# A change to a kernel

A Trainium2 kernel in Tile for eight cores. Each change is traced through the code before it is run; then its result is given, and at the end why.

## The inputs

From the reference program:

~~~python
kernel_name = 'mk_recurrent_d1_jaxref_r8_89405d'
_drawn_inputs = setup_float32
def setup_float32(seed: int=0):
    np.random.seed(seed)
    _w = jnp.asarray
    def _L0_attn_setup():
        import jax, jax.numpy as jnp
        import numpy as np
        D = 128
        H = 16
        DH = D // H
        key = jax.random.key(0)
        ks = jax.random.split(key, 7)
        s = 0.02
        return {'z': jax.random.normal(ks[0], (8, 128, D), dtype=jnp.float32), 'ln_w': jnp.ones((D,), dtype=jnp.float32), 'ln_b': jnp.zeros((D,), dtype=jnp.float32), 'W_qkv': jax.random.normal(ks[1], (D, 3 * D), dtype=jnp.float32) * s, 'b_qkv': jnp.zeros((3 * D,), dtype=jnp.float32), 'W_proj': jax.random.normal(ks[2], (D, D), dtype=jnp.float32) * s, 'b_proj': jnp.zeros((D,), dtype=jnp.float32)}
    _L0_attn_in = _L0_attn_setup()
    def _L0_ffn_setup():
        import jax, jax.numpy as jnp
        import numpy as np
        from jax import lax
        D = 128
        H = 512
        E = 8
        TOPK = 2
        key = jax.random.key(0)
        ks = jax.random.split(key, 7)
        s = 0.02
        return {'x': jax.random.normal(ks[0], (2, 256, D), dtype=jnp.float32), 'W1': jax.random.normal(ks[1], (E, D, H), dtype=jnp.float32) * s, 'b1': jnp.zeros((E, H), dtype=jnp.float32), 'W2': jax.random.normal(ks[2], (E, H, D), dtype=jnp.float32) * s, 'b2': jnp.zeros((E, D), dtype=jnp.float32), 'Wr': jax.random.normal(ks[3], (D, E), dtype=jnp.float32) * s, 'br': jnp.zeros((E,), dtype=jnp.float32)}
    _L0_ffn_in = _L0_ffn_setup()
    _d = {'L0_attn_z': _L0_attn_in['z'], 'L0_attn_ln_w': _L0_attn_in['ln_w'], 'L0_attn_ln_b': _L0_attn_in['ln_b'], 'L0_attn_W_qkv': _L0_attn_in['W_qkv'], 'L0_attn_b_qkv': _L0_attn_in['b_qkv'], 'L0_attn_W_proj': _L0_attn_in['W_proj'], 'L0_attn_b_proj': _L0_attn_in['b_proj'], 'L0_ffn_W1': _L0_ffn_in['W1'], 'L0_ffn_b1': _L0_ffn_in['b1'], 'L0_ffn_W2': _L0_ffn_in['W2'], 'L0_ffn_b2': _L0_ffn_in['b2'], 'L0_ffn_Wr': _L0_ffn_in['Wr'], 'L0_ffn_br': _L0_ffn_in['br']}
    _x0 = _d['L0_attn_z']
    _d['L0_attn_z'] = jax.random.normal(jax.random.fold_in(jax.random.key(0), 1), (4, 1024, 128), dtype=_x0.dtype)
    del _x0
    return _d
def setup_float32(seed=0):
    import zlib
    import numpy as np
    out = dict(_drawn_inputs(seed))
    spreads = {'L0_attn_ln_w': (1.0, 0.6),
     'L0_attn_ln_b': (0.0, 0.8),
     'L0_attn_b_qkv': (0.0, 0.8),
     'L0_attn_b_proj': (0.0, 0.8),
     'L0_ffn_b1': (0.0, 0.8),
     'L0_ffn_b2': (0.0, 0.1),
     'L0_ffn_br': (0.0, 0.1)}
    factors = {'L0_attn_W_qkv': 8.0, 'L0_attn_W_proj': 8.0, 'L0_ffn_W1': 2.961, 'L0_ffn_W2': 2.671}
    for name, (base, spread) in spreads.items():
        noise = np.random.default_rng([zlib.crc32(name.encode()), seed]).standard_normal(out[name].shape)
        drawn = base * np.exp(spread * noise) if base else spread * noise
        out[name] = jnp.asarray(drawn.astype(out[name].dtype))
    for name, factor in factors.items():
        out[name] = (out[name] * factor).astype(out[name].dtype)
    return out
def setup_inputs():
    return {k: jnp.asarray(v).astype(jnp.bfloat16) for k, v in setup_float32(0).items()}
~~~

## The kernel

This version passes the check below. Lines that stand in the diff are not repeated here, as marked.

~~~python
# ... lines 1 to 4 stand in the diff
from concourse.libnrt import (
    PhysicalAddress,
    get_dma_mask_from_physical,
    logical_to_physical_core_id,
# ... lines 9 to 15 stand in the diff
AX = mybir.AxisListType
P = 128
D = 128
H = 16
DH = 8
E = 8
HID = 512
EPS = 1e-5
LOG2E = 1.4426950408889634
QSCALE = 128.0 * LOG2E / math.sqrt(DH)
EXP_SCALE = math.log(2.0) / 128.0
DEN_LO = 1e-30
DEN_HI = 1e30
def input_shard_spec():
# ... lines 30 to 60 stand in the diff
    bv = const.tile([P, 1], BF16, name="bv")
# ... lines 62 to 323 stand in the diff
            r = arm.logical % 8
            phys = logical_to_physical_core_id(arm.logical - r, arm.node_id_4, trn_type="TRN2")
            pa = PhysicalAddress.from_phys(phys)
            if r == 0:
                cc.wait_entry_barrier(synchronizes=[every[:]])
                cc.wait_inc(cc.sems[0], 7 * 8, acquire=[every[:]])
            else:
                mask = get_dma_mask_from_physical(arm.pa.phys, phys)
                m8 = 0
                for b in range(16):
                    if mask >> b & 1 and bin(m8).count("1") < 8:
                        m8 |= 1 << b
                cc.remote_dma(every[:, r - 1], mine[:], remote_sem=cc.sems[0], pid=pa.pnc, routing_id=pa.rid,
                              dma_engine_mask=m8)
    ov = out.rearrange("b s d -> (b s) d").rearrange("(r p n) d -> p r n d", r=8, p=P, n=4)
    with tc.If(nc.sync.snap(pid) == 0):
        nc.sync.dma_start(out=ov[:, 0], in_=mine[:])
        nc.sync.dma_start(out=ov[:, 1:8], in_=every[:])
    ctx.close()
~~~

## The check

Each version is built for the chip and then run in the instruction-level simulator with its race detector on. The run must end, and the outputs must be finite and agree with the reference within bounds. A version can fail by a data race, a semaphore race, a deadlock, NaN or inf, wrong values, a read of memory that it has not written, or a refusal by the build. The simulator fills memory that was never written with NaN and refuses most reads of bytes that still belong to an earlier tile. Tile gives a tile its slot at its first write; tiles of one tag take their slots in the order in which the code first writes them, while other ready work may be reordered; a deadlock over slots is found when the kernel is built. The race detector takes semaphore waits and drains, with what follows from them, as order. Queue order serves between TensorE's matmuls and transposes, except in the row-tile case below; on another engine it does not order a compute instruction's write after an earlier compute instruction's read, whatever the distance. It also counts as data races, when nothing orders them, two engines on one PSUM bank and 32-partition quadrant, reads included; two matmuls from different row tiles of one tiling mode into one bank and quadrant; and two Pool instructions in which different Q7 cores both read or both write the same 16 partitions, the cores being counted from each operand's start partition. A wait on an engine's compute instruction covers its earlier compute instructions. Most reads of SBUF or PSUM bytes last written under another tensor's name are refused, padding included.

## Change 1, to the kernel above

~~~diff
--- before.py
+++ after.py
@@ -1,4 +1,5 @@
 import math
+from contextlib import ExitStack
 import concourse.bass as bass
 import concourse.tile as tile
 from concourse import mybir
@@ -9,7 +10,6 @@
 )
 FP32 = mybir.dt.float32
 BF16 = mybir.dt.bfloat16
-I16 = mybir.dt.int16
 I32 = mybir.dt.int32
 ACT = mybir.ActivationFunctionType
 ALU = mybir.AluOpType
@@ -30,31 +30,25 @@
     return {"L0_attn_z": (("core_a", "core_b"), None, None)}
 def kernel(tc, ins, outs):
     nc = tc.nc
-    PE = mybir.EngineType.PE
     out = outs[0]
     z = ins["L0_attn_z"]
     pid = nc.sync.partition_id()
     half = nc.sync.snap(pid % 2)
     off_own = half * 512
     off_oth = 512 - half * 512
-    from contextlib import ExitStack
     ctx = ExitStack()
     const = ctx.enter_context(tc.tile_pool(name="const", bufs=1))
-    work = ctx.enter_context(tc.tile_pool(name="work", bufs=3))
+    work = ctx.enter_context(tc.tile_pool(name="work", bufs=2))
     ptp = ctx.enter_context(tc.tile_pool(name="ptp", bufs=6))
-    htp = ctx.enter_context(tc.tile_pool(name="htp", bufs=4))
+    htp = ctx.enter_context(tc.tile_pool(name="htp", bufs=6))
     psS = ctx.enter_context(tc.tile_pool(name="psS", bufs=3, space=bass.MemoryType.PSUM))
-    psA = ctx.enter_context(tc.tile_pool(name="psA", bufs=1, space=bass.MemoryType.PSUM))
-    psM = ctx.enter_context(tc.tile_pool(name="psM", bufs=1, space=bass.MemoryType.PSUM))
+    psA = ctx.enter_context(tc.tile_pool(name="psA", bufs=2, space=bass.MemoryType.PSUM))
     xall = const.tile([P, 8, D], BF16, name="xall")
-    nc.sync.dma_start(out=xall[:, 0:4, :], in_=z[0, bass.ds(off_own, 512), :].rearrange("(p n) d -> p n d", n=4))
-    nc.sync.dma_start(out=xall[:, 4:8, :], in_=z[0, bass.ds(off_oth, 512), :].rearrange("(p n) d -> p n d", n=4))
     w1 = const.tile([P, E, HID], BF16, name="w1")
     w2 = const.tile([P, E, 4, D], BF16, name="w2")
     wqkv = const.tile([P, 3 * D], BF16, name="wqkv")
     wp = const.tile([P, D], BF16, name="wp")
     wr = const.tile([P, E], BF16, name="wr")
-    b1 = const.tile([P, HID], BF16, name="b1")
     b2 = const.tile([E, D], BF16, name="b2")
     lnw = const.tile([P, 1], BF16, name="lnw")
     lnb = const.tile([P, 1], BF16, name="lnb")
@@ -62,262 +56,424 @@
     bqk = const.tile([1, 2 * D], BF16, name="bqk")
     bpb = const.tile([P, D], BF16, name="bpb")
     brb = const.tile([P, E], BF16, name="brb")
-    nc.vector.memset(b1[:], 0.0)
     W1 = ins["L0_ffn_W1"]
     W2 = ins["L0_ffn_W2"]
-    nc.gpsimd.dma_start(out=w1[:, 0:2, :], in_=W1[0:2].rearrange("e d h -> d e h"))
+    row = lambda ap: ap.rearrange("(o c) -> o c", o=1)
+    col = lambda ap: ap.rearrange("(p o) -> p o", o=1)
+    nc.sync.dma_start(out=xall[:, 0:4, :], in_=z[0, bass.ds(off_own, 512), :].rearrange("(p n) d -> p n d", n=4))
+    nc.sync.dma_start(out=xall[:, 4:8, :], in_=z[0, bass.ds(off_oth, 512), :].rearrange("(p n) d -> p n d", n=4))
+    nc.scalar.dma_start(out=w1[:, 0:2, :], in_=W1[0:2].rearrange("e d h -> d e h"))
+    nc.scalar.dma_start(out=lnw[:], in_=col(ins["L0_attn_ln_w"]))
+    nc.scalar.dma_start(out=lnb[:], in_=col(ins["L0_attn_ln_b"]))
     nc.sync.dma_start(out=wqkv[:], in_=ins["L0_attn_W_qkv"][:, :])
-    nc.sync.dma_start(out=b1[0:E, :], in_=ins["L0_ffn_b1"][:, :])
-    nc.scalar.dma_start(out=lnw[:], in_=ins["L0_attn_ln_w"].rearrange("(p o) -> p o", o=1))
-    nc.scalar.dma_start(out=lnb[:], in_=ins["L0_attn_ln_b"].rearrange("(p o) -> p o", o=1))
+    nc.sync.dma_start(out=wr[:], in_=ins["L0_ffn_Wr"][:, :])
+    nc.sync.dma_start(out=brb[:], in_=row(ins["L0_ffn_br"]).broadcast_to([P, E]))
+    nc.sync.dma_start(out=bqk[:], in_=row(ins["L0_attn_b_qkv"][0:2 * D]))
+    nc.sync.dma_start(out=w2[:, 0:4], in_=W2[0:4].rearrange("e (p c) d -> p e c d", c=4))
+    nc.sync.dma_start(out=w1[:, 5:8, :], in_=W1[5:8].rearrange("e d h -> d e h"))
+    nc.sync.dma_start(out=b2[:], in_=ins["L0_ffn_b2"][:, :])
+    nc.sync.dma_start(out=w2[:, 4:8], in_=W2[4:8].rearrange("e (p c) d -> p e c d", c=4))
+    nc.sync.dma_start(out=wp[:], in_=ins["L0_attn_W_proj"][:, :])
+    nc.sync.dma_start(out=bv[:], in_=col(ins["L0_attn_b_qkv"][2 * D:3 * D]))
+    nc.sync.dma_start(out=bpb[:], in_=row(ins["L0_attn_b_proj"]).broadcast_to([P, D]))
+    identf = const.tile([P, 64], FP32, name="identf")
+    ident = identf[:].bitcast(BF16)
+    nc.gpsimd.memset(identf[:], 0.0)
+    nc.gpsimd.affine_select(out=ident, in_=ident, compare_op=ALU.not_equal, fill=1.0,
+                            base=0, pattern=[[-1, P]], channel_multiplier=1)
+    b1f = const.tile([P, HID // 2], FP32, name="b1f")
+    b1 = b1f[:].bitcast(BF16)
+    nc.gpsimd.memset(b1f[:], 0.0)
+    nc.gpsimd.dma_start(out=b1[0:E, :], in_=ins["L0_ffn_b1"][:, :])
     nc.gpsimd.dma_start(out=w1[:, 2:5, :], in_=W1[2:5].rearrange("e d h -> d e h"))
-    nc.gpsimd.dma_start(out=w1[:, 5:8, :], in_=W1[5:8].rearrange("e d h -> d e h"))
-    nc.scalar.dma_start(out=bqk[:], in_=ins["L0_attn_b_qkv"][0:2 * D].rearrange("(o c) -> o c", o=1))
-    nc.sync.dma_start(out=wr[:], in_=ins["L0_ffn_Wr"][:, :])
-    nc.sync.dma_start(out=bv[:], in_=ins["L0_attn_b_qkv"][2 * D:3 * D].rearrange("(p o) -> p o", o=1))
-    nc.sync.dma_start(out=brb[:], in_=ins["L0_ffn_br"].rearrange("(o c) -> o c", o=1).broadcast_to([P, E]))
-    nc.gpsimd.dma_start(out=w2[:, 0:4], in_=W2[0:4].rearrange("e (p c) d -> p e c d", c=4))
-    nc.gpsimd.dma_start(out=w2[:, 4:8], in_=W2[4:8].rearrange("e (p c) d -> p e c d", c=4))
-    nc.sync.dma_start(out=wp[:], in_=ins["L0_attn_W_proj"][:, :])
-    nc.sync.dma_start(out=bpb[:], in_=ins["L0_attn_b_proj"].rearrange("(o c) -> o c", o=1).broadcast_to([P, D]))
-    nc.sync.dma_start(out=b2[:], in_=ins["L0_ffn_b2"][:, :])
-    ident = const.tile([P, P], BF16, name="ident")
-    nc.vector.memset(ident[:], 0.0)
-    nc.gpsimd.affine_select(out=ident[:], in_=ident[:], compare_op=ALU.not_equal, fill=1.0,
-                            base=0, pattern=[[-1, P]], channel_multiplier=1)
-    one = const.tile([1, 1], BF16, name="one")
-    nc.vector.memset(one[:], 1.0)
-    sel = const.tile([P, P], BF16, name="sel")
-    nc.vector.memset(sel[:], 0.0)
-    for j in range(4):
-        nc.vector.memset(sel[32 * j:32 * j + 8, 32 * j + 8:32 * j + 9], -0.5)
-    wqp = const.tile([P, 4, 4, 32], BF16, name="wqp")
-    wkp = const.tile([P, 4, 4, 32], BF16, name="wkp")
+    wqpf = const.tile([P, 256], FP32, name="wqpf")
+    wkpf = const.tile([P, 256], FP32, name="wkpf")
+    nc.gpsimd.memset(wqpf[:], 0.0)
+    nc.gpsimd.memset(wkpf[:], 0.0)
+    wqp = wqpf[:].bitcast(BF16).rearrange("p (g j r) -> p g j r", g=4, j=4)
+    wkp = wkpf[:].bitcast(BF16).rearrange("p (g j r) -> p g j r", g=4, j=4)
     bqp = const.tile([1, 4, 4, 32], BF16, name="bqp")
     bkp = const.tile([1, 4, 4, 32], BF16, name="bkp")
-    nc.gpsimd.memset(wqp[:], 0.0)
-    nc.gpsimd.memset(wkp[:], 0.0)
-    nc.vector.memset(bqp[:], 0.0)
-    nc.vector.memset(bkp[:], 0.0)
-    vaug = const.tile([P, 8, H, 9], BF16, name="vaug")
-    nc.gpsimd.memset(vaug[:], 1.0)
-    epsb = const.tile([P, 1], FP32, name="epsb")
+    nc.gpsimd.memset(bqp[:], 0.0)
+    nc.gpsimd.memset(bkp[:], 0.0)
+    nc.gpsimd.memset(bkp[:, :, :, 8:9], 1.0)
+    one = const.tile([1, 1], BF16, name="one")
+    nc.gpsimd.memset(one[:], 1.0)
+    onesb = const.tile([P, P], BF16, name="onesb")
+    nc.gpsimd.memset(onesb[:], 1.0)
+    nc.gpsimd.tensor_copy(wqp[:, :, :, 0:8], wqkv[:, 0:128].rearrange("p (g j r) -> p g j r", g=4, j=4))
+    nc.gpsimd.tensor_copy(wkp[:, :, :, 0:8], wqkv[:, 128:256].rearrange("p (g j r) -> p g j r", g=4, j=4))
+    nc.gpsimd.tensor_copy(bqp[:, :, :, 0:8], bqk[:, 0:128].rearrange("p (g j r) -> p g j r", g=4, j=4))
+    nc.gpsimd.tensor_copy(bkp[:, :, :, 0:8], bqk[:, 128:256].rearrange("p (g j r) -> p g j r", g=4, j=4))
+    vaugf = const.tile([P, 8 * H * 16], FP32, name="vaugf")
+    vaug = vaugf[:].bitcast(BF16).rearrange("p (c h r) -> p c h r", c=8, h=H)
+    nc.gpsimd.memset(vaugf[:], 0.0)
+    nc.gpsimd.memset(vaug[:, :, :, 8:9], 1.0)
+    self_ = const.tile([P, 64], FP32, name="self_")
+    sel = self_[:].bitcast(BF16)
+    nc.gpsimd.memset(self_[:], 0.0)
+    for j in range(4):
+        nc.gpsimd.memset(sel[32 * j:32 * j + 8, 32 * j + 8:32 * j + 9], -0.5)
+    sel18 = const.tile([P, 2, 9], BF16, name="sel18")
+    idq = ident.rearrange("p (jj ci r) -> p jj ci r", jj=2, ci=2)
+    nc.gpsimd.tensor_add(sel18[:], idq[:, :, 0, 0:9], idq[:, :, 1, 0:9])
     xn = const.tile([P, 4, D], BF16, name="xn")
     zp = const.tile([P, 8, D], BF16, name="zp")
     xnT = const.tile([P, 512], BF16, name="xnT")
     xT = const.tile([P, 512], BF16, name="xT")
     znT = const.tile([P, 1024], BF16, name="znT")
     lnw32 = const.tile([P, 2], FP32, name="lnw32")
-    nc.vector.tensor_copy(lnw32[:, 0:1], lnw[:])
-    nc.vector.tensor_copy(lnw32[:, 1:2], lnb[:])
-    mean_o = None
-    rst_o = None
-    for hf in range(2):
+    rst = const.tile([P, 2, 8], FP32, name="rst")
+    mean = const.tile([P, 8], FP32, name="mean")
+    def ln_stats(hf):
         bn = work.tile([P, 4, 6], FP32, name="bn", tag="bn")
         for n in range(4):
             nc.vector.bn_stats(out=bn[:, n, :], in_=xall[:, hf * 4 + n, :])
-        mean = const.tile([P, 4], FP32, name=f"mean{hf}")
+        m = mean[:, hf * 4:hf * 4 + 4]
         dif = work.tile([P, 4], FP32, name="dif", tag="dif")
         m2 = work.tile([P, 4], FP32, name="m2", tag="m2")
         var = work.tile([P, 4], FP32, name="var", tag="var")
-        nc.vector.tensor_add(mean[:], bn[:, :, 1], bn[:, :, 4])
+        vv = work.tile([P, 2, 4], FP32, name="vv", tag="vv")
         nc.vector.tensor_sub(dif[:], bn[:, :, 1], bn[:, :, 4])
-        nc.vector.tensor_scalar(out=mean[:], in0=mean[:], scalar1=0.5, scalar2=None, op0=ALU.mult)
         nc.vector.tensor_add(m2[:], bn[:, :, 2], bn[:, :, 5])
         nc.vector.scalar_tensor_tensor(out=dif[:], in0=dif[:], scalar=0.25, in1=dif[:], op0=ALU.mult, op1=ALU.mult)
         nc.vector.scalar_tensor_tensor(out=var[:], in0=m2[:], scalar=1.0 / D, in1=dif[:], op0=ALU.mult, op1=ALU.add)
-        vv = work.tile([P, 2, 4], FP32, name="vv", tag="vv")
         nc.vector.tensor_scalar(out=vv[:, 0, :], in0=var[:], scalar1=EPS, scalar2=None, op0=ALU.add)
-        nc.vector.tensor_scalar(out=vv[:, 1, :], in0=var[:], scalar1=1.0 + EPS, scalar2=EPS * EPS, op0=ALU.mult, op1=ALU.add)
+        nc.vector.tensor_scalar(out=vv[:, 1, :], in0=var[:], scalar1=1.0 + EPS, scalar2=EPS * EPS, op0=ALU.mult,
+                                op1=ALU.add)
         sq = work.tile([P, 2, 4], FP32, name="sq", tag="sq")
         nc.scalar.activation(sq[:], vv[:], ACT.Sqrt)
-        rst = const.tile([P, 2, 4], FP32, name=f"rst{hf}")
-        nc.vector.reciprocal(rst[:], sq[:])
-        if hf == 0:
-            mean_o, rst_o = mean, rst
-            for n in range(4):
-                nc.vector.tensor_scalar(out=xn[:, n, :], in0=xall[:, n, :], scalar1=mean[:, n:n + 1],
-                                        scalar2=rst[:, 0, n:n + 1], op0=ALU.subtract, op1=ALU.mult)
-        for n in range(4):
-            nc.vector.tensor_scalar(out=zp[:, hf * 4 + n, :], in0=xall[:, hf * 4 + n, :], scalar1=mean[:, n:n + 1],
-                                    scalar2=rst[:, 1, n:n + 1], op0=ALU.subtract, op1=ALU.mult)
-        if hf == 0:
-            tp = psM.tile([P, 512], BF16, name="tp", tag="m")
-            for n in range(4):
-                nc.tensor.transpose(tp[:, n * P:(n + 1) * P], xn[:, n, :], ident[:])
-            nc.vector.tensor_copy(xnT[:], tp[:])
-        tp = psM.tile([P, 512], BF16, name="tp", tag="m")
-        for n in range(4):
-            nc.tensor.transpose(tp[:, n * P:(n + 1) * P], zp[:, hf * 4 + n, :], ident[:])
+        nc.vector.tensor_add(m, bn[:, :, 1], bn[:, :, 4])
+        nc.vector.tensor_scalar(out=m, in0=m, scalar1=0.5, scalar2=None, op0=ALU.mult)
+        return sq
+    def ln_recip(hf, sq):
+        nc.vector.reciprocal(rst[:, :, hf * 4:hf * 4 + 4], sq[:])
+    def apply(dst, i, n):
+        nc.vector.tensor_scalar(out=dst[:, n, :], in0=xall[:, n, :], scalar1=mean[:, n:n + 1],
+                                scalar2=rst[:, i, n:n + 1], op0=ALU.subtract, op1=ALU.mult)
+    def transpose4(src, n0):
+        tp = psA.tile([P, 512], BF16, name="tp", tag="av")
+        for n in range(4):
+            nc.tensor.transpose(tp[:, n * P:(n + 1) * P], src[:, n0 + n, :], ident)
+        return tp
+    sq0 = ln_stats(0)
+    ln_recip(0, sq0)
+    for n in range(4):
+        apply(xn, 0, n)
+    sq1 = ln_stats(1)
+    tp = transpose4(xn, 0)
+    nc.vector.tensor_copy(xnT[:], tp[:])
+    tpx = transpose4(xall, 0)
+    ln_recip(1, sq1)
+    for n in range(4):
+        apply(zp, 1, n)
+    nc.vector.tensor_copy(xT[:], tpx[:])
+    nc.vector.tensor_copy(lnw32[:, 0:1], lnw[:])
+    nc.vector.tensor_copy(lnw32[:, 1:2], lnb[:])
+    bcol = const.tile([P, 8], FP32, name="bcol")
+    swr = const.tile([P, E], FP32, name="swr")
+    lg = const.tile([P, 4, E], FP32, name="lg")
+    wts = const.tile([P, 4, E], FP32, name="wts")
+    wtb = const.tile([P, 4, E], BF16, name="wtb")
+    wT = const.tile([E, 512], BF16, name="wT")
+    yacc = const.tile([P, 4, D], FP32, name="yacc")
+    qp = const.tile([P, 4, 512], BF16, name="qp")
+    kp = const.tile([P, 4, 1024], BF16, name="kp")
+    w1v = w1[:].rearrange("p e (h c) -> p e c h", c=4)
+    b1v = b1.rearrange("p (h c) -> p c h", c=4)
+    def zn_half(hf):
+        tp = transpose4(zp, hf * 4)
         nc.vector.tensor_scalar(out=znT[:, hf * 512:(hf + 1) * 512], in0=tp[:], scalar1=lnw32[:, 0:1],
                                 scalar2=lnw32[:, 1:2], op0=ALU.mult, op1=ALU.add)
-    nc.vector.tensor_copy(wqp[:, :, :, 0:8], wqkv[:, 0:128].rearrange("p (g j r) -> p g j r", g=4, j=4))
-    nc.vector.tensor_copy(wkp[:, :, :, 0:8], wqkv[:, 128:256].rearrange("p (g j r) -> p g j r", g=4, j=4))
-    nc.vector.tensor_copy(bqp[:, :, :, 0:8], bqk[:, 0:128].rearrange("p (g j r) -> p g j r", g=4, j=4))
-    nc.vector.tensor_copy(bkp[:, :, :, 0:8], bqk[:, 128:256].rearrange("p (g j r) -> p g j r", g=4, j=4))
-    nc.vector.memset(bkp[:, :, :, 8:9], 1.0)
-    bcol_ps = psM.tile([P, 8], FP32, name="bcol_ps", tag="m")
-    for i, (bp_) in enumerate((bqp, bkp)):
-        for g in range(4):
-            nc.tensor.matmul(bcol_ps[:, i * 4 + g:i * 4 + g + 1], lhsT=bp_[:, g].rearrange("p j r -> p (j r)"), rhs=one[:],
-                             start=True, stop=True)
-    bcol = const.tile([P, 8], FP32, name="bcol")
-    nc.vector.tensor_copy(bcol[:], bcol_ps[:])
-    tp = psM.tile([P, 512], BF16, name="tp", tag="m")
-    for n in range(4):
-        nc.tensor.transpose(tp[:, n * P:(n + 1) * P], xall[:, n, :], ident[:])
-    nc.vector.tensor_copy(xT[:], tp[:])
-    onesb = const.tile([P, P], BF16, name="onesb")
-    nc.vector.memset(onesb[:], 1.0)
-    rps = psM.tile([P, 5, E], FP32, name="rps", tag="m")
-    for n in range(4):
-        nc.tensor.matmul(rps[:, n, :], lhsT=xT[:, n * P:(n + 1) * P], rhs=wr[:], start=True, stop=True)
-    nc.tensor.matmul(rps[:, 4, :], lhsT=onesb[:], rhs=wr[:], start=True, stop=True)
-    swr = const.tile([P, E], FP32, name="swr")
-    nc.vector.tensor_copy(swr[:], rps[:, 4, :])
-    lg = const.tile([P, 4, E], FP32, name="lg")
-    mt = const.tile([P, 4, E], FP32, name="mt")
-    for n in range(4):
-        nc.vector.tensor_scalar(out=mt[:, n, :], in0=swr[:], scalar1=mean_o[:, n:n + 1], scalar2=None, op0=ALU.mult)
-    nc.vector.tensor_sub(lg[:], rps[:, 0:4, :], mt[:])
-    for n in range(4):
-        nc.vector.scalar_tensor_tensor(out=lg[:, n, :], in0=lg[:, n, :], scalar=rst_o[:, 0, n:n + 1], in1=brb[:],
-                                       op0=ALU.mult, op1=ALU.add)
-    top8 = const.tile([P, 4, 8], FP32, name="top8")
-    for n in range(4):
-        nc.vector.max(out=top8[:, n, :], in_=lg[:, n, :])
-    msk = const.tile([P, 4, E], FP32, name="msk")
-    nc.vector.tensor_tensor(out=msk[:], in0=lg[:], in1=top8[:, :, 1:2].broadcast_to([P, 4, E]), op=ALU.is_ge)
-    nc.vector.tensor_sub(lg[:], lg[:], top8[:, :, 0:1].broadcast_to([P, 4, E]))
-    rex = const.tile([P, 4, E], FP32, name="rex")
-    nc.scalar.activation(rex[:], lg[:], ACT.Exp)
-    nc.vector.tensor_mul(rex[:], rex[:], msk[:])
-    rsum = const.tile([P, 4], FP32, name="rsum")
-    nc.vector.tensor_reduce(out=rsum[:], in_=rex[:], axis=AX.X, op=ALU.add)
-    nc.vector.reciprocal(rsum[:], rsum[:])
-    wts = const.tile([P, 4, E], FP32, name="wts")
-    nc.vector.tensor_mul(wts[:], rex[:], rsum[:].rearrange("p (n o) -> p n o", o=1).broadcast_to([P, 4, E]))
-    wtb = const.tile([P, 4, E], BF16, name="wtb")
-    nc.vector.tensor_copy(wtb[:], wts[:])
-    wT = const.tile([E, 512], BF16, name="wT")
-    tp2 = psM.tile([E, 512], BF16, name="tp2", tag="m")
-    for n in range(4):
-        nc.tensor.transpose(tp2[:, n * P:(n + 1) * P], wtb[:, n, :], ident[:])
-    nc.vector.tensor_copy(wT[:], tp2[:])
-    yacc = const.tile([P, 4, D], FP32, name="yacc")
-    yps = psM.tile([P, 4, D], FP32, name="yps", tag="m")
-    for n in range(4):
-        nc.tensor.matmul(yps[:, n, :], lhsT=wT[:, n * P:(n + 1) * P], rhs=b2[:], start=(n == 0), stop=True,
-                         skip_group_check=True)
-    nc.vector.tensor_copy(yacc[:], yps[:])
-    w1v = w1[:].rearrange("p e (h c) -> p e c h", c=4)
-    b1v = b1[:].rearrange("p (h c) -> p c h", c=4)
-    for e in range(E):
-        hts = []
-        for cp in range(2):
-            hp = psS.tile([P, 1024], FP32, name="hp", tag="S")
+    def router():
+        rps = psA.tile([P, 5, E], FP32, name="rps", tag="av")
+        for n in range(4):
+            nc.tensor.matmul(rps[:, n, :], lhsT=xT[:, n * P:(n + 1) * P], rhs=wr[:], start=True, stop=True)
+        nc.tensor.matmul(rps[:, 4, :], lhsT=onesb[:], rhs=wr[:], start=True, stop=True)
+        nc.vector.tensor_copy(swr[:], rps[:, 4, :])
+        for n in range(4):
+            nc.vector.tensor_scalar(out=lg[:, n, :], in0=swr[:], scalar1=mean[:, n:n + 1], scalar2=None, op0=ALU.mult)
+        nc.vector.tensor_sub(lg[:], rps[:, 0:4, :], lg[:])
+        for n in range(4):
+            nc.vector.scalar_tensor_tensor(out=lg[:, n, :], in0=lg[:, n, :], scalar=rst[:, 0, n:n + 1], in1=brb[:],
+                                           op0=ALU.mult, op1=ALU.add)
+        top8 = work.tile([P, 4, 8], FP32, name="top8", tag="top8")
+        for n in range(4):
+            nc.vector.max(out=top8[:, n, :], in_=lg[:, n, :])
+        msk = work.tile([P, 4, E], FP32, name="msk", tag="msk")
+        nc.vector.tensor_tensor(out=msk[:], in0=lg[:], in1=top8[:, :, 1:2].broadcast_to([P, 4, E]), op=ALU.is_ge)
+        nc.vector.tensor_sub(lg[:], lg[:], top8[:, :, 0:1].broadcast_to([P, 4, E]))
+        th = work.tile([P, 4, E], FP32, name="th", tag="th")
+        nc.scalar.activation(th[:], lg[:], ACT.Tanh, scale=0.5)
+        dn = work.tile([P, 4, E], FP32, name="dn", tag="dn")
+        nc.vector.tensor_scalar(out=dn[:], in0=th[:], scalar1=-1.0, scalar2=1.0, op0=ALU.mult, op1=ALU.add)
+        nc.vector.reciprocal(dn[:], dn[:])
+        nc.vector.scalar_tensor_tensor(out=lg[:], in0=th[:], scalar=1.0, in1=dn[:], op0=ALU.add, op1=ALU.mult)
+        nc.vector.tensor_mul(lg[:], lg[:], msk[:])
+        rsum = work.tile([P, 4], FP32, name="rsum", tag="rsum")
+        nc.vector.tensor_reduce(out=rsum[:], in_=lg[:], axis=AX.X, op=ALU.add)
+        nc.vector.reciprocal(rsum[:], rsum[:])
+        nc.vector.tensor_mul(wts[:], lg[:], rsum[:].rearrange("p (n o) -> p n o", o=1).broadcast_to([P, 4, E]))
+        nc.vector.tensor_copy(wtb[:], wts[:])
+        tp2 = psA.tile([E, 512], BF16, name="tp2", tag="av")
+        for n in range(4):
+            nc.tensor.transpose(tp2[:, n * P:(n + 1) * P], wtb[:, n, :], ident)
+        nc.vector.tensor_copy(wT[:], tp2[:])
+        yps = psA.tile([P, 4, D], FP32, name="yps", tag="av")
+        for n in range(4):
+            nc.tensor.matmul(yps[:, n, :], lhsT=wT[:, n * P:(n + 1) * P], rhs=b2[:], start=(n == 0), stop=True,
+                             skip_group_check=True)
+        nc.vector.tensor_copy(yacc[:], yps[:])
+    def qk_bias():
+        bcol_ps = psA.tile([P, 8], FP32, name="bcol_ps", tag="av")
+        for i, (bp_) in enumerate((bqp, bkp)):
+            for g in range(4):
+                nc.tensor.matmul(bcol_ps[:, i * 4 + g:i * 4 + g + 1], lhsT=bp_[:, g].rearrange("p j r -> p (j r)"),
+                                 rhs=one[:], start=True, stop=True)
+        nc.vector.tensor_copy(bcol[:], bcol_ps[:])
+    class Gelu:
+        def __init__(self, e, cp, hts):
+            self.e, self.cp, self.hts = e, cp, hts
+        def fill(self):
+            self.ps = psS.tile([P, 1024], FP32, name="hp", tag="S")
             for ci in range(2):
-                c = cp * 2 + ci
-                sl = hp[:, ci * 512:(ci + 1) * 512]
-                nc.tensor.matmul(sl, lhsT=w1v[:, e, c, :], rhs=xnT[:], start=True, stop=False)
-                nc.tensor.matmul(sl, lhsT=b1v[:, c, :], rhs=ident[:, e:e + 1].broadcast_to([P, 512]), start=False, stop=True)
+                c = self.cp * 2 + ci
+                sl = self.ps[:, ci * 512:(ci + 1) * 512]
+                nc.tensor.matmul(sl, lhsT=w1v[:, self.e, c, :], rhs=xnT[:], start=True, stop=False)
+                nc.tensor.matmul(sl, lhsT=b1v[:, c, :], rhs=ident[:, self.e:self.e + 1].broadcast_to([P, 512]),
+                                 start=False, stop=True)
+        def act(self):
             ht = htp.tile([P, 1024], BF16, name="ht", tag="ht")
-            nc.scalar.activation(ht[:], hp[:], ACT.Gelu)
-            hts.append(ht)
-        yps = psM.tile([P, 4, D], FP32, name="yps", tag="m")
-        for n in range(4):
-            for c in range(4):
-                nc.tensor.matmul(yps[:, n, :], lhsT=hts[c // 2][:, (c % 2) * 512 + n * P:(c % 2) * 512 + (n + 1) * P],
-                                 rhs=w2[:, e, c, :], start=(n == 0 and c == 0), stop=(c == 3), skip_group_check=True)
-        for n in range(4):
-            nc.vector.scalar_tensor_tensor(out=yacc[:, n, :], in0=yps[:, n, :], scalar=wts[:, n, e:e + 1],
-                                           in1=yacc[:, n, :], op0=ALU.mult, op1=ALU.add)
-    qp = const.tile([P, 4, 512], BF16, name="qp")
-    kp = const.tile([P, 4, 1024], BF16, name="kp")
-    for g in range(4):
-        ps = psS.tile([P, 1024], FP32, name="kps", tag="S")
-        for i in range(2):
-            nc.tensor.matmul(ps[:, i * 512:(i + 1) * 512], lhsT=wkp[:, g].rearrange("p j r -> p (j r)"),
-                             rhs=znT[:, i * 512:(i + 1) * 512], start=True, stop=True)
-        nc.vector.tensor_scalar(out=kp[:, g, :], in0=ps[:], scalar1=bcol[:, 4 + g:5 + g], scalar2=None, op0=ALU.add)
-        ps = psS.tile([P, 1024], FP32, name="qps", tag="S")
-        nc.tensor.matmul(ps[:, 0:512], lhsT=wqp[:, g].rearrange("p j r -> p (j r)"), rhs=znT[:, 0:512],
-                         start=True, stop=False, skip_group_check=True)
-        qs = work.tile([P, 512], BF16, name="qs", tag="qs")
-        nc.scalar.activation(qs[:], ps[:, 0:512], ACT.Square, bias=bcol[:, g:g + 1])
-        nc.tensor.matmul(ps[:, 0:512], lhsT=sel[:], rhs=qs[:], start=False, stop=True, skip_group_check=True)
-        nc.vector.tensor_scalar(out=qp[:, g, :], in0=ps[:, 0:512], scalar1=bcol[:, g:g + 1], scalar2=QSCALE,
-                                op0=ALU.add, op1=ALU.mult)
-        if g == 0:
+            nc.scalar.activation(ht[:], self.ps[:], ACT.Gelu)
+            self.hts[self.cp] = ht
+        def use(self):
+            if self.cp == 0:
+                return
+            e, hts = self.e, self.hts
+            yps = psA.tile([P, 4, D], FP32, name="yps", tag="av")
+            for n in range(4):
+                for c in range(4):
+                    nc.tensor.matmul(yps[:, n, :],
+                                     lhsT=hts[c // 2][:, (c % 2) * 512 + n * P:(c % 2) * 512 + (n + 1) * P],
+                                     rhs=w2[:, e, c, :], start=(n == 0 and c == 0), stop=(c == 3),
+                                     skip_group_check=True)
+            for n in range(4):
+                nc.vector.scalar_tensor_tensor(out=yacc[:, n, :], in0=yps[:, n, :], scalar=wts[:, n, e:e + 1],
+                                               in1=yacc[:, n, :], op0=ALU.mult, op1=ALU.add)
+    class KJob:
+        def __init__(self, g):
+            self.g = g
+        def fill(self):
+            self.ps = psS.tile([P, 1024], FP32, name="kps", tag="S")
             for i in range(2):
-                ps = psS.tile([P, 1024], FP32, name="vps", tag="S")
-                for c in range(4):
-                    nc.tensor.matmul(ps[:, c * P:(c + 1) * P], lhsT=znT[:, (i * 4 + c) * P:(i * 4 + c + 1) * P],
-                                     rhs=wqkv[:, 256:384], start=(c == 0), stop=True, skip_group_check=True)
-                nc.vector.tensor_copy(vaug[:, i * 4:(i + 1) * 4, :, 0:8],
-                                      ps[:, 0:512].rearrange("p (c h r) -> p c h r", c=4, h=H))
-    cps = psM.tile([P, D], FP32, name="cps", tag="m")
-    nc.tensor.matmul(cps[:], lhsT=bv[:].broadcast_to([P, P]), rhs=wp[:], start=True, stop=True)
+                nc.tensor.matmul(self.ps[:, i * 512:(i + 1) * 512], lhsT=wkp[:, self.g].rearrange("p j r -> p (j r)"),
+                                 rhs=znT[:, i * 512:(i + 1) * 512], start=True, stop=True)
+        def act(self):
+            nc.vector.tensor_scalar(out=kp[:, self.g, :], in0=self.ps[:], scalar1=bcol[:, 4 + self.g:5 + self.g],
+                                    scalar2=None, op0=ALU.add)
+        def use(self):
+            pass
+    class QJob(KJob):
+        def fill(self):
+            self.ps = psS.tile([P, 1024], FP32, name="qps", tag="S")
+            nc.tensor.matmul(self.ps[:, 0:512], lhsT=wqp[:, self.g].rearrange("p j r -> p (j r)"), rhs=znT[:, 0:512],
+                             start=True, stop=False, skip_group_check=True)
+        def act(self):
+            g, ps = self.g, self.ps
+            qs = work.tile([P, 512], BF16, name="qs", tag="qs")
+            nc.scalar.activation(qs[:], ps[:, 0:512], ACT.Square, bias=bcol[:, g:g + 1])
+            nc.tensor.matmul(ps[:, 0:512], lhsT=sel, rhs=qs[:], start=False, stop=True, skip_group_check=True)
+            nc.vector.tensor_scalar(out=qp[:, g, :], in0=ps[:, 0:512], scalar1=bcol[:, g:g + 1], scalar2=QSCALE,
+                                    op0=ALU.add, op1=ALU.mult)
+    class VJob:
+        def fill(self):
+            self.ps = psS.tile([P, 1024], FP32, name="vps", tag="S")
+            for c in range(8):
+                nc.tensor.matmul(self.ps[:, c * P:(c + 1) * P], lhsT=znT[:, c * P:(c + 1) * P],
+                                 rhs=wqkv[:, 256:384], start=(c % 4 == 0), stop=True, skip_group_check=True)
+        def act(self):
+            nc.vector.tensor_copy(vaug[:, :, :, 0:8], self.ps[:].rearrange("p (c h r) -> p c h r", c=8, h=H))
+        def use(self):
+            pass
+    class Att:
+        def __init__(self, qt, dst):
+            self.qt, self.dst = qt, dst
+            self.av = None
+            self.ot = const.tile([P, 4, 2, 256], BF16, name="ot", tag="ot")
+        def jobs(self, qb):
+            return [ExpJob(self, qb, g, cp, hp) for g in range(4) for cp in range(4) for hp in range(2)]
+    class ExpJob:
+        def __init__(self, att, qb, g, cp, hp):
+            self.att, self.qb, self.g, self.cp, self.hp = att, qb, g, cp, hp
+        def fill(self):
+            self.ps = psS.tile([P, 2, 2, 256], FP32, name="S", tag="S")
+            for ci in range(2):
+                c = self.cp * 2 + ci
+                for jj in range(2):
+                    r = 32 * (self.hp * 2 + jj)
+                    nc.tensor.matmul(self.ps[:, jj, ci, :], lhsT=kp[r:r + 32, self.g, c * P:(c + 1) * P],
+                                     rhs=self.att.qt[r:r + 32, self.g, self.qb * 256:(self.qb + 1) * 256],
+                                     start=True, stop=True)
+        def act(self):
+            self.pt = ptp.tile([P, 2, 2, 256], BF16, name="pt", tag="pt")
+            nc.scalar.activation(self.pt[:], self.ps[:], ACT.Exp, scale=EXP_SCALE)
+        def use(self):
+            att, cp, hp, g = self.att, self.cp, self.hp, self.g
+            if cp == 0 and hp == 0:
+                att.av = psA.tile([P, 2, 256], FP32, name="av", tag="av")
+            for jj in range(2):
+                h = g * 4 + hp * 2 + jj
+                for ci in range(2):
+                    c = cp * 2 + ci
+                    r = 32 * (jj * 2 + ci)
+                    nc.tensor.matmul(att.av[r:r + 32, hp, :], lhsT=vaug[:, c, h, :], rhs=self.pt[:, jj, ci, :],
+                                     start=(cp == 0 and hp == 0), stop=(cp == 3), skip_group_check=True)
+            if cp == 3 and hp == 1:
+                nc.vector.tensor_copy(att.ot[:, g], att.av[:])
+    class SumJob:
+        def __init__(self, att, qb):
+            self.att, self.qb = att, qb
+        def fill(self):
+            self.ps = psS.tile([P, 2, H, 9], FP32, name="os", tag="S")
+            first = True
+            for n in range(2):
+                for g in range(4):
+                    for hp in range(2):
+                        h = g * 4 + hp * 2
+                        nc.tensor.matmul(self.ps[:, n, h:h + 2, :].rearrange("p h r -> p (h r)"),
+                                         lhsT=self.att.ot[:, g, hp, n * P:(n + 1) * P],
+                                         rhs=sel18[:].rearrange("p h r -> p (h r)"), start=first, stop=True,
+                                         skip_group_check=True)
+                        first = False
+        def act(self):
+            nc.vector.tensor_copy(self.att.dst[:, self.qb * 2:self.qb * 2 + 2], self.ps[:])
+        def use(self):
+            pass
+    def run(jobs):
+        n = len(jobs)
+        for k in range(min(3, n)):
+            jobs[k].fill()
+        for k in range(0, n, 2):
+            jobs[k].act()
+            if k + 1 < n:
+                jobs[k + 1].act()
+            for m in (k + 3, k + 4):
+                if m < n:
+                    jobs[m].fill()
+            for m in (k - 1, k):
+                if m >= 0:
+                    jobs[m].use()
+        if n % 2 == 0:
+            jobs[n - 1].use()
+    class Do:
+        def __init__(self, *fns):
+            self.fns = fns
+        def fill(self):
+            pass
+        def act(self):
+            pass
+        def use(self):
+            for f in self.fns:
+                f()
     crow = const.tile([P, D], FP32, name="crow")
-    nc.vector.tensor_add(crow[:], cps[:], bpb[:])
     gate = const.tile([P, 4, D], FP32, name="gate")
     base = const.tile([P, 4, D], FP32, name="base")
-    nc.scalar.activation(gate[:], yacc[:], ACT.Tanh, scale=0.5)
-    nc.vector.scalar_tensor_tensor(out=gate[:], in0=gate[:], scalar=1.0, in1=yacc[:], op0=ALU.add, op1=ALU.mult)
-    nc.vector.tensor_scalar(out=gate[:], in0=gate[:], scalar1=0.5, scalar2=None, op0=ALU.mult)
-    for n in range(4):
-        nc.vector.tensor_scalar(out=base[:, n, :], in0=xall[:, n, :], scalar1=mean_o[:, n:n + 1],
-                                scalar2=rst_o[:, 0, n:n + 1], op0=ALU.subtract, op1=ALU.mult)
-        nc.vector.tensor_add(base[:, n, :], base[:, n, :], crow[:])
-    nc.vector.tensor_mul(base[:], base[:], gate[:])
-    nc.vector.tensor_add(base[:], base[:], xall[:, 0:4, :])
+    def gate_base():
+        cps = psA.tile([P, D], FP32, name="cps", tag="av")
+        nc.tensor.matmul(cps[:], lhsT=bv[:].broadcast_to([P, P]), rhs=wp[:], start=True, stop=True)
+        nc.vector.tensor_add(crow[:], cps[:], bpb[:])
+        nc.scalar.activation(gate[:], yacc[:], ACT.Tanh, scale=0.5)
+        nc.vector.scalar_tensor_tensor(out=gate[:], in0=gate[:], scalar=1.0, in1=yacc[:], op0=ALU.add, op1=ALU.mult)
+        nc.vector.tensor_scalar(out=gate[:], in0=gate[:], scalar1=0.5, scalar2=None, op0=ALU.mult)
+        for n in range(4):
+            nc.vector.tensor_scalar(out=base[:, n, :], in0=xall[:, n, :], scalar1=mean[:, n:n + 1],
+                                    scalar2=rst[:, 0, n:n + 1], op0=ALU.subtract, op1=ALU.mult)
+            nc.vector.tensor_add(base[:, n, :], base[:, n, :], crow[:])
+        nc.vector.tensor_mul(base[:], base[:], gate[:])
+        nc.vector.tensor_add(base[:], base[:], xall[:, 0:4, :])
     osum = const.tile([P, 4, H, 9], FP32, name="osum")
-    for qb in range(2):
-        av = psA.tile([P, 2, H, 9], FP32, name="av", tag="av")
-        first = True
+    mine = const.tile([P, 4, D], BF16, name="mine")
+    def finish(dst, qb):
+        s = slice(qb * 2, qb * 2 + 2)
+        rden = work.tile([P, 2, H], FP32, name="rden", tag="rden")
+        on = work.tile([P, 2, D], BF16, name="on", tag="on")
+        onT = work.tile([P, 256], BF16, name="onT", tag="onT")
+        tmp = work.tile([P, 2, D], FP32, name="tmp", tag="tmp")
+        nc.vector.reciprocal(rden[:], dst[:, s, :, 8])
+        nc.vector.tensor_tensor(out=on[:].rearrange("p n (h r) -> p n h r", h=H), in0=dst[:, s, :, 0:8],
+                                in1=rden[:].rearrange("p n (h o) -> p n h o", o=1).broadcast_to([P, 2, H, 8]),
+                                op=ALU.mult)
+        tp = psA.tile([P, 256], BF16, name="tp", tag="av")
+        for n in range(2):
+            nc.tensor.transpose(tp[:, n * P:(n + 1) * P], on[:, n, :], ident)
+        nc.vector.tensor_copy(onT[:], tp[:])
+        fps = psA.tile([P, 2, D], FP32, name="fps", tag="av")
+        for n in range(2):
+            nc.tensor.matmul(fps[:, n, :], lhsT=onT[:, n * P:(n + 1) * P], rhs=wp[:], start=(n == 0), stop=True,
+                             skip_group_check=True)
+        nc.vector.tensor_mul(tmp[:], fps[:], gate[:, s])
+        nc.vector.tensor_add(mine[:, s], tmp[:], base[:, s])
+    att = Att(qp, osum)
+    gelus = [Gelu(e, cp, hts) for e, hts in enumerate([{} for _ in range(E)]) for cp in range(2)]
+    zn_half(0)
+    for n in range(4, 8):
+        apply(zp, 1, n)
+    zn_half(1)
+    qk_bias()
+    order = gelus[0:1] + [Do(router)] + gelus[1:4] + [VJob()] + gelus[4:6]
+    for g in range(4):
+        order += [KJob(g), gelus[6 + g * 2], QJob(g), gelus[7 + g * 2]]
+    order += gelus[14:]
+    e0 = att.jobs(0)
+    e1 = att.jobs(1)
+    order += e0[:6] + [Do(gate_base)] + e0[6:]
+    order += e1[:6] + [SumJob(att, 0)] + e1[6:10] + [Do(lambda: finish(osum, 0))] + e1[10:]
+    run(order)
+    run([SumJob(att, 1)])
+    finish(osum, 1)
+    bad = const.tile([P, 1], FP32, name="bad")
+    ok = const.tile([P, 4, H], FP32, name="ok")
+    ok2 = const.tile([P, 4, H], FP32, name="ok2")
+    nc.vector.tensor_scalar(out=ok[:], in0=osum[:, :, :, 8], scalar1=DEN_LO, scalar2=None, op0=ALU.is_ge)
+    nc.vector.tensor_scalar(out=ok2[:], in0=osum[:, :, :, 8], scalar1=DEN_HI, scalar2=None, op0=ALU.is_le)
+    nc.vector.tensor_mul(ok[:], ok[:], ok2[:])
+    nc.vector.tensor_reduce(out=bad[:], in_=ok[:].rearrange("p n h -> p (n h)"), axis=AX.X, op=ALU.min)
+    badb = const.tile([P, 1], BF16, name="badb")
+    nc.vector.tensor_scalar(out=badb[:], in0=bad[:], scalar1=-1.0, scalar2=1.0, op0=ALU.mult, op1=ALU.add)
+    bps = psA.tile([1, 1], FP32, name="bps", tag="av")
+    nc.tensor.matmul(bps[:], lhsT=badb[:], rhs=onesb[:, 0:1], start=True, stop=True)
+    badi = const.tile([1, 1], I32, name="badi")
+    nc.vector.tensor_copy(badi[:], bps[:])
+    nbad = nc.values_load(badi[:], min_val=0, max_val=P)
+    with tc.If(nbad != 0):
+        smax = const.tile([P, 4, 4, P], BF16, name="smax")
+        qm = const.tile([P, 4, 512], BF16, name="qm")
+        osum2 = const.tile([P, 4, H, 9], FP32, name="osum2")
+        nc.vector.memset(smax[:], 0.0)
+        for n in range(4):
+            for g in range(4):
+                for j in range(4):
+                    r = 32 * j
+                    sp = psS.tile([P, 1024], FP32, name="sp", tag="S")
+                    for i in range(2):
+                        nc.tensor.matmul(sp[:, i * 512:(i + 1) * 512], lhsT=qp[r:r + 8, g, n * P:(n + 1) * P],
+                                         rhs=kp[r:r + 8, g, i * 512:(i + 1) * 512], start=True, stop=True)
+                    mx = work.tile([P, 1], FP32, name="mx", tag="mx")
+                    nc.vector.tensor_reduce(out=mx[:], in_=sp[:], axis=AX.X, op=ALU.max)
+                    nc.vector.tensor_scalar(out=smax[:, n, g, r + 8:r + 9], in0=mx[:], scalar1=-1.0, scalar2=None,
+                                            op0=ALU.mult)
         for g in range(4):
-            for cp in range(4):
-                pts = []
-                for hp_ in range(2):
-                    S = psS.tile([P, 2, 2, 256], FP32, name="S", tag="S")
-                    for jj in range(2):
-                        j = hp_ * 2 + jj
-                        for ci in range(2):
-                            c = cp * 2 + ci
-                            nc.tensor.matmul(S[:, jj, ci, :], lhsT=kp[32 * j:32 * j + 32, g, c * P:(c + 1) * P],
-                                             rhs=qp[32 * j:32 * j + 32, g, qb * 256:(qb + 1) * 256],
-                                             start=True, stop=True)
-                    pt = ptp.tile([P, 2, 2, 256], BF16, name="pt", tag="pt")
-                    nc.scalar.activation(pt[:], S[:], ACT.Exp, scale=EXP_SCALE)
-                    pts.append(pt)
-                for hp_ in range(2):
-                    for jj in range(2):
-                        h = g * 4 + hp_ * 2 + jj
-                        for ci in range(2):
-                            c = cp * 2 + ci
-                            for nn in range(2):
-                                nc.tensor.matmul(av[:, nn, h, :], lhsT=pts[hp_][:, jj, ci, nn * P:(nn + 1) * P],
-                                                 rhs=vaug[:, c, h, :], start=first, stop=(c == 7), skip_group_check=True)
-                                first = False
-        nc.vector.tensor_copy(osum[:, qb * 2:qb * 2 + 2], av[:])
-    mine = const.tile([P, 4, D], BF16, name="mine")
-    rden = const.tile([P, 4, H], FP32, name="rden")
-    on = const.tile([P, 4, D], BF16, name="on")
-    onT = const.tile([P, 512], BF16, name="onT")
-    nc.vector.reciprocal(rden[:], osum[:, :, :, 8])
-    nc.vector.tensor_tensor(out=on[:].rearrange("p n (h r) -> p n h r", h=H), in0=osum[:, :, :, 0:8],
-                            in1=rden[:].rearrange("p n (h o) -> p n h o", o=1).broadcast_to([P, 4, H, 8]), op=ALU.mult)
-    tp = psM.tile([P, 512], BF16, name="tp", tag="m")
-    for n in range(4):
-        nc.tensor.transpose(tp[:, n * P:(n + 1) * P], on[:, n, :], ident[:])
-    nc.vector.tensor_copy(onT[:], tp[:])
-    fps = psM.tile([P, 4, D], FP32, name="fps", tag="m")
-    for n in range(4):
-        nc.tensor.matmul(fps[:, n, :], lhsT=onT[:, n * P:(n + 1) * P], rhs=wp[:], start=(n == 0), stop=True,
-                         skip_group_check=True)
-    tmp = const.tile([P, 4, D], FP32, name="tmp")
-    nc.vector.tensor_mul(tmp[:], fps[:], gate[:])
-    nc.vector.tensor_add(mine[:], tmp[:], base[:])
+            tp = psA.tile([P, 512], BF16, name="tp", tag="av")
+            for n in range(4):
+                nc.tensor.transpose(tp[:, n * P:(n + 1) * P], smax[:, n, g, :], ident)
+            nc.vector.tensor_copy(qm[:, g], tp[:])
+            for j in range(4):
+                nc.vector.tensor_copy(qm[32 * j:32 * j + 8, g], qp[32 * j:32 * j + 8, g])
+        att2 = Att(qm, osum2)
+        for qb in range(2):
+            run(att2.jobs(qb))
+            run([SumJob(att2, qb)])
+            finish(osum2, qb)
     every = const.tile([P, 7, 4, D], BF16, name="every")
     with tc.collective(replica_groups=[list(range(8))], shared_outs=[every[:]], sems=1) as cc:
         for arm in tc.SwitchCoreId([mybir.EngineType.Pool], n=256):
~~~

### Trace

1. The diff in order.
 - Imports: `ExitStack` moves up and `I16` goes.
 - Pools: `work` 3→2, `htp` 4→6, `psM` dropped, `psA` 1→2.
 - Loads: queues change, `lnw`, `lnb` and the first `w1` part on `nc.scalar`.
 - Constants: `identf`, `b1f`, `wqpf`, `wkpf`, `vaugf`, `self_` become FP32 tiles viewed as BF16, filled on Pool; `sel18` is new.
 - LayerNorm: split into `ln_stats`, `ln_recip`, `apply`; `mean` and `rst` are shared tiles.
 - Router: Exp becomes Tanh.
 - Work becomes jobs driven by `run`.
 - Attention: AV product transposed into four column tiles, summed by `SumJob`.
 - Tail: `finish` per half, and a new `If` on `nbad`.

2. PSUM banks. A `psS` slot is [P,1024] FP32, 4096 bytes, two banks; three make six. A `psA` slot is at most [P,512] FP32, one bank; two make two. The total is eight of eight.

3. Does `run` ever need a fourth "S" slot? Jobs 0, 1, 2 are filled. At k=0: act 0, 1; fill 3, 4; use 0. At k=2: act 2, 3; fill 5, 6; use 1, 2. The last access to each "S" tile is in its `act`, so 3 and 4 take the slots of 0 and 1 while 2 is live. `act(k+1)` needs fills through k+1, and the earlier trip reached k+2. `Do` takes no slot. The order holds 8+16+2+33+34=93 jobs, so the last trip is k=92 with uses 91 and 92, and the even-length tail line is rightly skipped. For `run([SumJob])`, n=1: fill, act, use.

4. Can tag "av" deadlock? One `att.av` stays live from its g's job 0 to job 7. `gate_base` comes after `e0[:6]`, with av(g=0) live: `cps` takes the other slot and is freed by the `crow` add. `finish` comes after `e1[:10]`, with av(g=1) live: `tp` takes the free slot, `onT` frees it, then `fps` takes a free slot. The next av is first written only later. The router's `rps`, `tp2`, `yps` follow each other. At the start `tp` and `tpx` hold two slots, and the `xnT` and `xT` copies free them before `zn_half`. No cycle appears.

5. `pt` and `ht` slots: after the acts of a trip only k-1, k, k+1 are unused, three of six `pt`. For `ht`, a cp=0 tile waits for its cp=1 use; about four are live, of six.

6. AV accumulation. `vaugf` has 8·16·16=2048 FP32, 4096 BF16, so r=32: eight values, a one at 8, zeros at 9–31. The output is `att.av[r:r+32, hp, :]` with r=0, 32, 64, 96: K=128, one row tile, four column tiles. Does the missing start at hp=1 add to stale data? The tile is exactly one bank. At cp=0, hp=0 each quadrant gets one matmul with start, which by the Trainium skill's PSUM page clears the bits of the whole bank in that quadrant. The hp=1 columns then have clear bits, so their first write overwrites; cp=1..3 add. All 128 rows and both hp are written before `att.ot[:, g]` is copied.

7. `sel18` is ident[p, 64jj+r] + ident[p, 64jj+32+r], r<9, and sums the two ci quadrants per jj. The `SumJob` output [P,2,16,9] is 288 FP32, 1152 bytes, one bank; only the first matmul starts, the rest write disjoint columns with clear bits. Head h=4g+2hp+jj matches `h:h+2`. Numerator and denominator pass through BF16, a modest rounding beside a BF16 output.

8. Does `SumJob(att, 0)` read `ot` too early, or after the second half overwrote it? e0[31] has index 58, SumJob 65, e1[7] 67. Job 65 is filled at k=62, after uses through 60, so every qb=0 copy precedes it. The qb=1 copy for g=0 is e1[7].use, later. `finish(osum, 0)` sits at 70, after the act at k=64.

9. Scores: with jj outermost in [P,2,2,256], jj picks the bank, so the two row tiles of a job never share one. A slot changes row tile only after ACT has read it. Both ci use start on disjoint columns and nothing accumulates there.

10. Router: (1+tanh(x/2))/(1−tanh(x/2)) equals exp(x). After subtracting the maximum, x≤0, so `dn` lies in [1,2] and the reciprocal is safe. `lg` is used as product, difference and logit in turn, each reader before the next write. `router` is index 1 and used at k=2, just before job 2's use; `wts` and `yacc` exist by the first cp=1 use.

11. LayerNorm: `ln_stats(1)` writes mean[4:8] and `ln_recip(1, sq1)` writes rst[:, :, 4:8] before `apply(zp, 1, n)` for n=4..7. Both halves of `znT` are written before the K and V jobs.

12. Views: `identf` 64 FP32=128 BF16; `wqpf` 256=512=4·4·32; `b1f` 256=512. Memset and reads stay under one tile's name, and the full memset of `b1f` covers rows 8–127 before the load of `b1[0:E]`. All Pool operands are in SBUF.

13. Pool cores: `memset(self_[:])` starts at partition 0, so core 2 writes 32–47. `sel[32 * j:32 * j + 8, ...]` starts at 32, so core 0 writes there. Is that an unordered pair? The bytes overlap, so Tile's history holds a write-after-write dependency, and Tile generates every semaphore. The GPSIMD page says program order alone would not suffice across cores. The next Pool instruction, the `sel18` add, writes the same partitions in another tensor, with no shared bytes. If the detector goes by partitions alone, and Tile draws no wait, this would count as a race. That stays the main risk.

14. The flag: `badb`, `bps`, `badi` are written in turn; `onesb` is a full memset. `values_load` bounds 0..P suit a count. Inside the `If`, "ot" is taken a second time with bufs=1, after the last read of `att.ot` in `SumJob(att, 1)`. `smax` is zeroed, `qm` written whole by the transposes before rows 0–7 of each 32-row group are replaced. With ordinary denominators the branch is skipped; `mine` is already complete from `finish`.

15. Space: new tiles are a few KiB each; the growth is small.

16. Weighing: slots, accumulation bits, job order and algebra all close. The riskiest new access is the Pool memset of `sel` at partitions 32, 64 and 96; against the memset of `self_` the overlapping write closes it, a dependency Tile turns into a wait, but against the `sel18` add it stays open. The forecast is a pass, with a data race as the alternative.

Verdict before the run: it passes the check (chance of passing: 69 in 100).

### Result

The version passed the check.

## Why change 1 passed

A near version read memory that it had not written, or went out of bounds:

~~~text
concourse.bass_interp.WorkerFailure: Worker process crashed during simulation: 1 (exit code 1), 2 (exit code 1), 3 (exit code 1), 4 (exit code 1), 5 (exit code 1), 6 (exit code 1), 7 (exit code 1), 8 (exit code 1)
Worker 1 raised RuntimeError: Attempt to read data for sbuf tensor yacc_259 (id: 57) accessed memory that's uninitialized
(The other workers' errors are in this exception's `raised`, and on stderr.)
~~~

From that version to this one (the hunks that bear on the fault; 5 others are left out):

~~~diff
--- before.py
+++ after.py
@@ -236,7 +233,6 @@
         nc.vector.tensor_copy(bcol[:], bcol_ps[:])
     class Gelu:
-        hts = {}
-        def __init__(self, e, cp):
-            self.e, self.cp = e, cp
+        def __init__(self, e, cp, hts):
+            self.e, self.cp, self.hts = e, cp, hts
         def fill(self):
             self.ps = psS.tile([P, 1024], FP32, name="hp", tag="S")
@@ -250,9 +246,9 @@
             ht = htp.tile([P, 1024], BF16, name="ht", tag="ht")
             nc.scalar.activation(ht[:], self.ps[:], ACT.Gelu)
-            Gelu.hts[self.cp] = ht
+            self.hts[self.cp] = ht
         def use(self):
             if self.cp == 0:
                 return
-            e, hts = self.e, dict(Gelu.hts)
+            e, hts = self.e, self.hts
             yps = psA.tile([P, 4, D], FP32, name="yps", tag="av")
             for n in range(4):
@@ -419,5 +415,5 @@
         nc.vector.tensor_add(mine[:, s], tmp[:], base[:, s])
     att = Att(qp, osum)
-    gelus = [Gelu(e, cp) for e in range(E) for cp in range(2)]
+    gelus = [Gelu(e, cp, hts) for e, hts in enumerate([{} for _ in range(E)]) for cp in range(2)]
     zn_half(0)
     for n in range(4, 8):
@@ -425,5 +421,5 @@
     zn_half(1)
     qk_bias()
-    order = gelus[0:2] + [Do(router)] + gelus[2:4] + [VJob()] + gelus[4:6]
+    order = gelus[0:1] + [Do(router)] + gelus[1:4] + [VJob()] + gelus[4:6]
     for g in range(4):
         order += [KJob(g), gelus[6 + g * 2], QJob(g), gelus[7 + g * 2]]
~~~

The place most easily broken is the interleaving of `Do(router)` with the Gelu jobs. `Gelu.use` at cp=1 reads `wts` and accumulates into `yacc`, and both get their first values in `router()`. Recording follows `run`: each even k does two acts, two fills, then uses of k-1 and k.

Here `order = gelus[0:1] + [Do(router)] + gelus[1:4]` puts the router at index 1 and the first cp=1 Gelu at index 2. At k=2 the uses are 1, then 2, so `nc.vector.tensor_copy(yacc[:], yps[:])` comes before the first accumulation.

The near version had `gelus[0:2] + [Do(router)]`: the cp=1 Gelu sat at index 1 and the router at 2, so the same trip read `yacc` first. Its message names exactly that: `yacc_259` "accessed memory that's uninitialized".

The near version also shared one `Gelu.hts`. At k=2 the act of index 3 (cp=0 of the next e) would replace entry 0 before the use of index 1 copies the dictionary. Here each e has its own `{}`, passed as `hts`. That fault was not run apart from the first.

The rule comes from the code's recording order, together with the message.

On a chip. No chip run of this version is shown, and a pass in the simulator leaves that open.

The trace in hindsight. The forecast was right. Step 10 decided it: router at index 1, used at k=2 "just before job 2's use". Step 3's trip counts and its 93 jobs recount correctly.

Step 8's indices recount correctly too: "e0[31] has index 58, SumJob 65, e1[7] 67". Before e0 stand 26 jobs, so e0[31] is at 26+6+1+25=58, e1 starts at 59, `SumJob` is 65, e1[6] 66 and e1[7] 67; these hold. "`finish(osum, 0)` sits at 70" also holds. "after the act at k=64" holds, since job 65 is act k+1.

Step 5 never tests whose `ht` each use reads; the per-e dictionary closes that. The result settles step 13's doubt about Pool memsets on `sel`, for the checker only.

To carry over. When straight-line code becomes jobs run by a software pipeline, write out the order of act and use for the first trips, and check that the job giving an accumulator its first value is used before the first job that adds to it.
